# A change to a kernel

A Trainium2 kernel in raw Bass. Each change is traced through the code before it is run; then its result is given, and at the end why.

## The inputs

From the reference program:

~~~python
kernel_name = 'mk_audio_tower_d1_tok_audfeat256_r4_011a84'
~~~

The reference program's inputs, by name, type and shape:

~~~text
x: float32 [8, 375, 64]
L0_tok_l_in_w: float32 [192, 64]
L0_tok_l_in_b: float32 [192]
L0_tok_l_out_w: float32 [64, 64]
L0_tok_l_out_b: float32 [64]
L0_tok_ln1_g: float32 [64]
L0_tok_ln1_b: float32 [64]
L0_tok_ff_w1: float32 [256, 64]
L0_tok_ff_b1: float32 [256]
L0_tok_ff_w2: float32 [64, 256]
L0_tok_ff_b2: float32 [64]
L0_tok_ln2_g: float32 [64]
L0_tok_ln2_b: float32 [64]
L0_tok_m_in_w: float32 [192, 64]
L0_tok_m_in_b: float32 [192]
L0_tok_m_out_w: float32 [64, 64]
L0_tok_m_out_b: float32 [64]
L0_attn_W_Q: float32 [64, 64]
L0_attn_W_K: float32 [64, 64]
L0_attn_W_V: float32 [64, 64]
L0_ffn_Wq_pk: float32 [64, 512]
L0_ffn_pk_keys: float32 [2, 64, 8, 32]
L0_ffn_Wq: float32 [64, 512]
L0_ffn_keys_table: float32 [32768, 64]
L0_ffn_values_table: float32 [32768, 64]
L0_ffn_Wo: float32 [512, 64]
~~~

## The kernel

This version passes the check below. Parts that the changes do not touch are left out, as marked.

~~~python
from contextlib import ExitStack
import concourse.bass as bass
from concourse import mybir
import numpy as np
ALU = mybir.AluOpType
ACT = mybir.ActivationFunctionType
AX = mybir.AxisListType
F32 = mybir.dt.float32
F32R = mybir.dt.float32r
F16 = mybir.dt.float16
BF16 = mybir.dt.bfloat16
B, L, D = 8, 375, 64
NPAIR = B // 2
# ... lines 14 to 19 left out
H = 8
DH = D // H
# ... lines 22 to 29 left out
NCH = NKEY * NKEY // 128
# ... lines 31 to 36 left out
for _n, _w in (("dft", XCH * 2 * NF), ("pe", S), ("eye", 128), ("mean", 128), ("batch_head", 2 * H), ("rot", 128),
# ... lines 38 to 51 left out
def audio_tower(nc, consts, xrows, xcols, weights, biases, pkw, wq, wo, tables, out):
    with ExitStack() as ctx:
# ... lines 54 to 66 left out
        wf = sb("wf", [128, 2, H + 1, 2, NKEY])
# ... lines 68 to 71 left out
        retention_and_keys(nc, ps, hT, x2T, epst, cst, const, weight, wf, sel, eyeb, causb, wq, wo, tables, out)
def token_mixer(nc, ps, hT, const, weight, bias, epst, cst, wts, bia, consts, xrows, xcols, weights, biases,
                pkw, wf, sel, eyeb, causb):
    with ExitStack() as ctx:
        def sb(name, shape, dt=F32):
            return ctx.enter_context(nc.sbuf_tensor(name, shape, dt))
        def sem(name):
            return ctx.enter_context(nc.semaphore(name))
        pkw_sb = sb("pkw_sb", [DKEY, 2, H, 128])
        s_load, wf_zeroed, wf_mm, wf_ready, cast_done = sem("s_load"), sem("wf_zeroed"), sem("wf_mm"), sem("wf_ready"), sem("cast_done")
# ... lines 82 to 89 left out
        qz = sb("qz", [128, 2, H, S])
# ... lines 91 to 93 left out
        heads = sb("heads", [128, H])
# ... lines 95 to 110 left out
        om = sb("om", [128, NPAIR, 2 * H])
# ... lines 112 to 116 left out
        s_const, s_dft, s_sel, s_x, s_xT, s_w = sem("s_const"), sem("s_dft"), sem("s_sel"), sem("s_x"), sem("s_xT"), sem("s_w")
        dft_done, sq_done, power_done, amp_done = sem("dft_done"), sem("sq_done"), sem("power_done"), sem("amp_done")
        last_done, src_done = sem("last_done"), sem("src_done")
        qk_mm, v_mm, q_ready, k_ready, v_ready = sem("qk_mm"), sem("v_mm"), sem("q_ready"), sem("k_ready"), sem("v_ready")
        qz_ready, score_done, max_done, bo_mm = sem("qz_ready"), sem("score_done"), sem("max_done"), sem("bo_mm")
        oz_ready = sem("oz_ready")
        heads_step = sem("heads_step")
        exp_done, ptr_done, pt0_ready, pt1_ready = sem("exp_done"), sem("ptr_done"), sem("pt0_ready"), sem("pt1_ready")
        rz_ready, bo_ready, pv_done, oT_ready = sem("rz_ready"), sem("bo_ready"), sem("pv_done"), sem("oT_ready")
        proj_mm, res_done = sem("proj_mm"), sem("res_done")
        mean_mm, cen_done, sqr_done, var_mm, rstd_done, norm_done, ln_done = (
            sem("mean_mm"), sem("cen_done"), sem("sqr_done"), sem("var_mm"), sem("rstd_done"), sem("norm_done"), sem("ln_done"))
        ff1_mm, relu_done, ff2_mm = sem("ff1_mm"), sem("relu_done"), sem("ff2_mm")
        kv2_mm, q2_mm, kv2_ready, q2_ready, q2z_ready = sem("kv2_mm"), sem("q2_mm"), sem("kv2_ready"), sem("q2_ready"), sem("q2z_ready")
        s2_mm, soft2, p2_mm, p2T_ready, o2_mm, om_done, o2_ready, tau_mm = (
            sem("s2_mm"), sem("soft2"), sem("p2_mm"), sem("p2T_ready"), sem("o2_mm"), sem("om_done"), sem("o2_ready"), sem("tau_mm"))
        plus_done, tau_step, win_step, tsum_step, mix_done = sem("plus_done"), sem("tau_step"), sem("win_step"), sem("tsum_step"), sem("mix_done")
        warm_done, zero_done, vz_zeroed, vz_ready, log_done = sem("warm_done"), sem("zero_done"), sem("vz_zeroed"), sem("vz_ready"), sem("log_done")
# ... lines 135 to 138 left out
        with nc.Block() as block:
# ... lines 140 to 158 left out
            def _(pool):
# ... lines 160 to 177 left out
                def divide_by_sums(p, qt):
# ... lines 179 to 181 left out
                    for g in range(4):
                        hf, at = g % 2, 32 * g
                        a = nc.gpsimd.tensor_tensor(oT[at:at + 32, p, q0:q0 + m], oz[at:at + 32, qt, hf, 0:m], rz[at:at + 32, qt, 0:m], ALU.mult)
# ... lines 185 to 203 left out
            def _(pe):
# ... lines 205 to 249 left out
                def keep_busy(bank, count):
                    for _ in range(count):
                        nc.tensor.matmul(ps[:, bank, 0:2 * S], weight("q1"), src[:, two[0], :], start=True, stop=True)
# ... lines 253 to 277 left out
                keep_busy(5, 4)
# ... lines 279 to 282 left out
                keep_busy(5, 3)
# ... lines 284 to 297 left out
                for g in range(2):
                    pe.wait_ge(oT_ready, (NPAIR + 2, 2 * NPAIR + 2)[g])
                    nc.tensor.matmul(ps[:, 4 + g, 0:2 * S], weight("o1"), oT[:, two[g], :], start=True, stop=True).then_inc(proj_mm, 1)
                    if g == 0:
                        keep_busy(5, 2)
                    pe.wait_ge(res_done, g + 1)
                    nc.tensor.matmul(ps[:, g, 0:2 * S], const("mean"), x1[:, two[g], :], start=True, stop=True).then_inc(mean_mm, 1)
                    if g == 0:
                        keep_busy(5, 3)
# ... lines 307 to 309 left out
                keep_busy(6, 4)
# ... lines 311 to 326 left out
                keep_busy(6, 4)
# ... lines 328 to 348 left out
                for p in range(NPAIR):
                    for kt, (k0, kn) in enumerate(QT):
                        mm = nc.tensor.matmul(ps[:, 5, 2 * H * p:2 * H * (p + 1)], vt[0:kn, kt, 128 * p:128 * p + 128],
                                              p2T[0:kn, kt, 32 * p:32 * p + 2 * H], start=(kt == 0), stop=(kt == 1))
# ... lines 353 to 356 left out
                for k in range(2):
                    for h in range(H):
                        mm = nc.tensor.matmul(ps[0:64, k, 64 * h:64 * h + 64], pkw_sb[:, k, h, 0:64], pkw_sb[:, k, h, 64:128], start=True, stop=True)
                    mm.then_inc(wf_mm, 1)
                keep_busy(7, 9)
            @block.scalar
            def _(act):
# ... lines 364 to 400 left out
                def invert_sums(p, qt):
                    m = QT[qt][1]
                    act.wait_ge(oz_ready, 2 * p + (qt + 2))
                    for g in range(4):
                        hf, at, sums = g % 2, 32 * g, 32 * (g + 1 - 2 * (g % 2))
                        a = nc.scalar.activation(rz[at:at + 32, qt, 0:m], oz[sums:sums + 32, qt, hf, 0:m], ACT.Ln)
# ... lines 407 to 442 left out
                for k in range(2):
                    act.wait_ge(wf_mm, k + 1)
                    fused = ps[0:64, k, :].rearrange("p (h x) -> p h x", h=H)
                    nc.scalar.activation(wf[0:64, 0, 0:H, k, :], fused, ACT.Copy).then_inc(wf_ready, 1)
                    nc.scalar.activation(wf[64:128, 1, 0:H, k, :], fused, ACT.Copy).then_inc(wf_ready, 1)
            @block.vector
            def _(dve):
# ... lines 450 to 463 left out
                V.memset(wf[0:64, 0, H, :, :], 0.0).then_inc(wf_zeroed, 1)
                V.memset(wf[0:64, 1, :, :, :], 0.0).then_inc(wf_zeroed, 1)
                V.memset(wf[64:128, 1, H, :, :], 0.0).then_inc(wf_zeroed, 1)
# ... lines 467 to 496 left out
                V.tensor_tensor(heads[:, :], const("batch_head")[:, 0:H], const("batch_head")[:, H:2 * H], ALU.add).then_inc(heads_step, 1)
# ... lines 498 to 534 left out
                V.tensor_tensor(q2z[:, :, 0:2 * H], q2[:, :, None].to_broadcast([128, NPAIR, 2 * H]),
                                const("batch_head")[:, None, :].to_broadcast([128, NPAIR, 2 * H]), ALU.mult).then_inc(q2z_ready, 1)
# ... lines 537 to 548 left out
                V.tensor_tensor(om[:, :, :], ps[:, 5, 0:2 * H * NPAIR].rearrange("p (a h) -> p a h", a=NPAIR),
                                const("batch_head")[:, None, :].to_broadcast([128, NPAIR, 2 * H]), ALU.mult).then_inc(om_done, 1)
# ... lines 551 to 572 left out
                        V.tensor_scalar(tsum[:, 0, :], tau[:, 0, :], 1.0, None, ALU.add).then_inc(tsum_step, 1)
                    else:
                        dve.wait_ge(tsum_step, k)
                        V.scalar_tensor_tensor(tsum[:, k, :], tau[:, k, :], 1.0, tsum[:, k - 1, :], ALU.add, ALU.mult).then_inc(tsum_step, 1)
                    width = L - 2 * n + 1
                    frm = xT if k == 0 else win[:, (k - 1) % 2]
                    if k > 0:
                        dve.wait_ge(win_step, NPAIR * k)
                    for p in range(NPAIR):
                        V.scalar_tensor_tensor(win[:, k % 2, p, 0:width], frm[:, p, 0:width], tau[:, k, p:p + 1],
                                               frm[:, p, n:n + width], ALU.mult, ALU.add).then_inc(win_step, 1)
                dve.wait_ge(tsum_step, 5)
                V.reciprocal(tsum[:, 5, :], tsum[:, 4, :]).then_inc(tsum_step, 1)
                dve.wait_ge(tsum_step, 6)
                dve.wait_ge(win_step, 5 * NPAIR)
                for p in range(NPAIR):
                    V.tensor_scalar(hT[:, p, :], win[:, 0, p, 0:LOUT], tsum[:, 5, p:p + 1], None, ALU.mult).then_inc(mix_done, 1)
def retention_and_keys(nc, ps, hT, x2T, epst, cst, const, weight, wf, sel, eyeb, causb, wq, wo, tables, out):
    with ExitStack() as ctx:
        def sb(name, shape, dt=F32):
            return ctx.enter_context(nc.sbuf_tensor("k_" + name, shape, dt))
        def sem(name):
            return ctx.enter_context(nc.semaphore("k_" + name))
        NDC = NCH // 2
        WINDOW = (0, 2, 3, 1)
        STEPS = 6 + 6 + 6 + 1 + 3 + 3 + 3
        SPLIT = (1, 3)
        SPLITS = [d for d in range(NDC) if d % 4 in SPLIT]
        NSPLIT = len(SPLITS)
        NPART = 2 * NSPLIT // 8
        FIRST_ROW = (2, 6)
        RING, SPLIT_RING = 8, 4
        LEAD = 5
        MID0, MID1 = 6, 7
        tab = sb("tab", [128, 2, NCH, 128])
        tab_high = sb("tab_high", [128, 2, 2 * NSPLIT, 128], F32R)
        tab_low = sb("tab_low", [128, 2, 2 * NSPLIT, 128], F32R)
        wqh = sb("wqh", [128, 2, 128])
        wos = sb("wos", [128, H, D])
        y = sb("y", [128, B, NT, D])
        xs = sb("xs", [64, 2, LOUT])
        sS = sb("sS", [128, NT, 2, NKEY])
        rp = sb("rp", [128, NT, 2, NKEY])
        top = sb("top", [128, NT, 2, TOPK])
        cand = sb("cand", [128, NT, NCAND])
        rc = sb("rc", [128, NT, NCAND])
        fin = sb("fin", [128, NT, TOPK])
        small = sb("small", [128, 5, NT])
        MX, AM, FLOOR, DT, EDT = range(5)
        off = sb("off", [128, NT])
        ecs = sb("ecs", [128, NT, NCAND])
        zs = sb("zs", [128, NT])
        gain = sb("gain", [128, 2, NT])
        aS = sb("aS", [128, NT, 5, 32])
        spl = sb("spl", [128, NT, 5, 2, 32], F16)
        XW = 352
        X = sb("X", [128, 2, 4, XW], F16)
        W = sb("W", [128, RING, 2, LOUT])
        W_high = sb("W_high", [128, SPLIT_RING, 2, LOUT], F32R)
        W_low = sb("W_low", [128, SPLIT_RING, 2, LOUT], F32R)
        gains = sb("gains", [128, LOUT])
        kv = sb("kv", [128, LOUT])
        vw = sb("vw", [128, NT, D])
        qT = sb("qT", [128, 2, LOUT])
        qs = sb("qs", [64, LOUT])
        P = cst[:, CONST["cos"][0]:CONST["decay"][1]].rearrange("p (t s) -> p t s", t=NT)
        nmax = sb("nmax", [128, NT])
        zz = sb("zz", [128, NT])
        rz = sb("rz", [128, NT])
        PT = cst[:, CONST["sel"][0]:CONST["sel"][0] + NT * LOUT].rearrange("p (t s) -> p t s", t=NT)
        def pairs_of(t):
            return t.rearrange("p r k s -> p (r k) s")
        cen, sqr, rstd, rcos = [pairs_of(W[:, 2 * k:2 * k + 2, :, :]) for k in range(4)]
        raw = W[:, 0:4, :, :].rearrange("p (w r) k s -> p w (r k) s", w=2)
        spare = tab[:, 1, :, :].rearrange("p c d -> p (c d)")
        rqk = spare[:, 0:2 * NPAIR * LOUT].rearrange("p (w a s) -> p w a s", w=2, a=NPAIR)
        rv = y[:, :, :, :].rearrange("p b t d -> p (b t d)").rearrange("p (t n) -> p t n", t=NT)
# ... lines 650 to 655 stand in the diff
        zeroed, bank_zeroed, y_mm0, y_ready0 = sem("zeroed"), sem("bank_zeroed"), sem("y_mm0"), sem("y_ready0")
        mean_mm, cen_done, sqr_done, var_mm, log_done, rlog_done, ln_done = (
            sem("r_mean_mm"), sem("r_cen"), sem("r_sqr"), sem("r_var_mm"), sem("r_log"), sem("r_rstd"), sem("r_ln"))
        raw_mm, raw_ready, rot_mm, cos_done, sin_done, rot_ready = (
            sem("r_raw_mm"), sem("r_raw_ready"), sem("r_rot_mm"), sem("r_cos"), sem("r_sin"), sem("r_rot"))
        v_mm, v_ready, score_mm, dec_ready, ret_mm, ret_done = (
            sem("r_v_mm"), sem("r_v_ready"), sem("r_score_mm"), sem("r_dec"), sem("r_ret_mm"), sem("r_ret"))
        xs_ready, sim_mm, sim_ready, top_step, cand_step, mx_ready, floor_step, thr_step, rel_ready, ecs_ready, z_step, z_done, rz_z, gain_ready = (
            sem("xs_ready"), sem("sim_mm"), sem("sim_ready"), sem("top_step"), sem("cand_step"), sem("mx_ready"), sem("floor_step"), sem("thr_step"), sem("rel_ready"),
            sem("ecs_ready"), sem("z_step"), sem("z_done"), sem("rz_z"), sem("gain_ready"))
        a_ready, clamped, low_step, high_ready, x_even, x_odd = (
            sem("a_ready"), sem("clamped"), sem("low_step"), sem("high_ready"), sem("x_even"), sem("x_odd"))
        log_mm, e_done, w_done, main_done = sem("log_mm"), sem("e_done"), sem("w_done"), sem("main_done")
        q_second, qs_ready = sem("q_second"), sem("qs_ready")
        gains_mm, gains_ready, kv_ready, vw_mm, vw_ready, q_mm, qT_ready = (
            sem("gains_mm"), sem("gains_ready"), sem("kv_ready"), sem("vw_mm"), sem("vw_ready"), sem("q_mm"), sem("qT_ready"))
        s_mm, nmax_done, p_done, rz_ready, pn_ready, pt_mm, pt_ready, pt1_ready = (
            sem("s_mm"), sem("nmax_done"), sem("p_done"), sem("prz_ready"), sem("pn_ready"), sem("ppt_mm"),
            sem("ppt_ready"), sem("pt1_ready"))
        y_mm, y_done, last_mm = sem("y_mm"), sem("y_done"), sem("last_mm")
        AHEAD = {q_mm: 1, gain_ready: 1, main_done: 8, y_done: 1}
        def ahead(s):
            return AHEAD[s]
        def wait_alone(eng, s, value):
            eng.wait_ge(s, value)
            eng.sem_inc(passed, 1)
        def split_at(d):
            return SPLITS.index(d)
        def split_before(d, back):
            k = split_at(d) - back
            return SPLITS[k] if k >= 0 else SPLITS[k + NSPLIT] - NDC
        def part_of(t, slot, pair, half):
            if isinstance(pair, int):
                at = (2 * pair + half) * NPART
                return t[:, slot, at:at + NPART, :]
            return t[:, slot, bass.ds(pair * (2 * NPART) + half * NPART, NPART), :]
        def rows_of(slot, pair, half):
            first = FIRST_ROW[half]
            if isinstance(pair, int):
                return tab[:, slot, 8 * pair + first:8 * pair + first + NPART, :]
            return tab[:, slot, bass.ds(pair * 8 + first, NPART), :]
        def score_area(t, pj):
            return ((4 + pj, 0), (4 + pj, 128), (MID1, 0))[t]
        def value_area(t):
            return ((MID0, NT * 128), (MID0, NT * 128 + 64), (MID1, LOUT))[t]
        def sim_bank(n):
            return 5 if isinstance(n, int) and n == 0 else MID0
        def rounds(eng, body):
            with eng.Fori(0, H // 2) as hh:
                for slot in range(2):
                    body.head(hh, slot)
                    with eng.Fori(0, NPAIR) as pair:
                        for par in range(2):
                            g = hh * 8 + pair + 4 * slot
                            i = hh * 16 + pair * 2 + (8 * slot + par)
                            body.item(i, slot, par, g, pair)
# ... lines 712 to 729 stand in the diff
                    sync.dma_start(xs[:, par, :], x2T[64 * par:64 * par + 64, 1, :]).then_inc(xs_ready, 16)
                sync.wait_ge(zeroed, 9)
                sync.dma_start(qT[64:128, 1, :], qs[:, :]).then_inc(q_second, 16)
                def turn_scores(n, par):
                    wait_alone(sync, low_step, n + 1)
                    for odd, done in ((0, x_even), (1, x_odd)):
                        for t, (t0, m) in enumerate(TT):
                            rows = -(-m // 16) * 16
                            sync.dma_start_transpose(X[:, par, odd::2, t0:t0 + rows],
                                                     spl[0:rows, t, odd:odd + 4, :, :].rearrange("p b x j -> p (b x j)")).then_inc(done, 16)
                turn_scores(0, 0)
                sync.wait_ge(ret_mm, NPAIR)
                class Body:
                    @staticmethod
# ... lines 744 to 753 stand in the diff
                                sync.dma_start(xs[:, b, :], x2T[64 * b:64 * b + 64, bass.ds((pair + 2) % NPAIR, 1), :].rearrange("p a s -> p (a s)")).then_inc(xs_ready, 16)
                        if par == 0:
                            wait_alone(sync, s_mm, i + 1)
                            wait_alone(sync, qs_ready, g + 1)
                            sync.dma_start(qT[64:128, 1, :], qs[:, :]).then_inc(q_second, 16)
                rounds(sync, Body)
                sync.wait_ge(xs_ready, 32 * (H * NPAIR + 1))
                sync.wait_ge(q_second, 16 * (H * NPAIR + 1))
                sync.wait_ge(x_even, 48 * (H * B + 1))
                sync.wait_ge(x_odd, 48 * (H * B + 1))
            @block.tensor
            def _(pe):
                mm_, tr_ = nc.tensor.matmul, nc.tensor.transpose
                eye = const("eye")
                for p in range(NPAIR):
                    nc.tensor.matmul(ps[:, p, 0:LOUT], const("mean"), hT[:, p, :], start=True, stop=True).then_inc(mean_mm, 1)
                for p in range(NPAIR):
                    pe.wait_ge(sqr_done, p + 1)
                    nc.tensor.matmul(ps[:, 4 + p, 0:LOUT], const("mean"), sqr[:, p, :], start=True, stop=True).then_inc(var_mm, 1)
                def second_mean(p):
                    pe.wait_ge(ret_done, p + 1)
                    if p == 0:
                        pe.wait_ge(sin_done, 2 * NPAIR)
                    nc.tensor.matmul(ps[:, 4, 0:LOUT], const("mean"), hT[:, p, :], start=True, stop=True).then_inc(mean_mm, 1)
                def second_variance(p):
                    pe.wait_ge(sqr_done, NPAIR + p + 1)
                    if p == 1:
                        pe.wait_ge(sim_ready, 1)
                    if p > 1:
                        pe.wait_ge(log_done, NPAIR + p)
                    nc.tensor.matmul(ps[:, 5, 0:LOUT], const("mean"), sqr[:, p, :], start=True, stop=True).then_inc(var_mm, 1)
                for w in range(2):
                    for p in range(NPAIR):
                        pe.wait_ge(ln_done, p + 1)
                        if w == 1:
                            pe.wait_ge(log_done, NPAIR)
                        nc.tensor.matmul(ps[:, 4 * w + p, 0:LOUT], weight(("rq", "rk")[w]), x2T[:, p, :],
                                         start=True, stop=True).then_inc(raw_mm, 1)
                for w in range(2):
                    for p in range(NPAIR):
                        pe.wait_ge(raw_ready, NPAIR * w + p + 1)
                        nc.tensor.matmul(ps[:, 4 * w + p, 0:LOUT], const("rot"), raw[:, w, p, :],
                                         start=True, stop=True).then_inc(rot_mm, 1)
                for t, (t0, n) in enumerate(TT):
                    pe.wait_ge(sin_done, t + 1)
                    for p in range(NPAIR):
                        mm = nc.tensor.matmul(ps[0:n, t, 128 * p:128 * p + 128], x2T[:, p, t0:t0 + n], weight("rv"),
                                              start=True, stop=True)
                    mm.then_inc(v_mm, 1)
                pe.wait_ge(sin_done, 4)
                for _ in range(4):
                    mm_(ps[:, 3, 0:LOUT], const("mean"), x2T[:, 0, :], start=True, stop=True)
                def retention_scores(p):
                    pe.wait_ge(rot_ready, NPAIR + p + 1)
                    if p == 0:
                        pe.wait_ge(v_ready, NT)
                        pe.wait_ge(sin_done, 2 * NPAIR)
                    for t, (t0, n) in enumerate(TT):
                        if p > 0 and t < 2:
                            pe.wait_ge(dec_ready, 2 * NT * (p - 1) + (2, 6)[t])
                        for b2 in range(2):
                            rows = slice(64 * b2, 64 * b2 + 64)
                            mm = nc.tensor.matmul(ps[0:n, 2 * b2 + SBANK[t], SCOL[t]:SCOL[t] + LOUT - t0], rqk[rows, 1, p, t0:t0 + n],
                                                  rqk[rows, 0, p, t0:LOUT], start=True, stop=True)
                            if t != 1:
                                mm.then_inc(score_mm, 1)
                def mix(p):
                    if p >= 2:
                        pe.wait_ge(ret_done, p - 1)
                    for t, (t0, n) in enumerate(TT):
                        pe.wait_ge(dec_ready, 2 * NT * p + 2 * t + 2)
                        for b2 in range(2):
                            mm = nc.tensor.matmul(ps[64 * b2:64 * b2 + 64, 6 + p % 2, t0:LOUT],
                                                  rv[0:n, t, 128 * p + 64 * b2:128 * p + 64 * b2 + 64],
                                                  dec[p % 2][0:n, b2, DCOL[t]:DCOL[t] + LOUT - t0], start=(t == 0), stop=(t == NT - 1))
                    mm.then_inc(ret_mm, 1)
# ... lines 830 to 847 left out
                def table_sum(i, slot, par, d):
                    sums = ps[:, 4 + par, 0:LOUT]
                    if d not in SPLITS:
                        at = 8 * WINDOW[d // 4] + 2 * (d % 4)
                        pe.wait_ge(w_done, i * NDC + (d + 1))
                        for k in range(2):
                            mm = mm_(sums, tab[:, slot, at + k, :], W[:, d % RING, k, :], start=(d == 0 and k == 0),
                                     stop=(d == NDC - 1 and k == 1))
                    else:
                        q = split_at(d)
                        at = 2 * (WINDOW[d // 4] * len(SPLIT) + SPLIT.index(d % 4))
                        pe.wait_ge(high_done, i * NSPLIT + (q + 1))
                        for k in range(2):
                            for t in (tab_high, tab_low):
                                mm_(sums, t[:, slot, at + k, :], W_high[:, q % SPLIT_RING, k, :],
                                    start=(d == 0 and k == 0 and t is tab_high), stop=False)
                        pe.wait_ge(low_done, i * NSPLIT + (q + 1))
                        for k in range(2):
                            mm = mm_(sums, tab_high[:, slot, at + k, :], W_low[:, q % SPLIT_RING, k, :], start=False,
# ... lines 867 to 874 left out
                def queries(i, slot, pair, pj):
                    wait_alone(pe, kv_ready, i + 1)
                    mm_(ps[:, 4 + pj, 0:LOUT], wqh[:, slot, :], x2T[:, bass.ds(pair, 1), :].rearrange("p a s -> p (a s)"),
                        start=True, stop=True).then_inc(q_mm, 1)
                def project_values(t, head):
                    t0, m = TT[t]
                    bank, c0 = value_area(t)
                    rhs = wos[0:64, head, :] if isinstance(head, int) else wos[0:64, bass.ds(head, 1), :].rearrange("p a d -> p (a d)")
                    return mm_(ps[0:m, bank, c0:c0 + 64], kv[0:64, t0:t0 + m], rhs, start=(bank == MID0), stop=(bank == MID0))
                def causal_mask(t, pj):
                    t0, m = TT[t]
                    bank, c0 = score_area(t, pj)
                    mm_(ps[0:m, bank, c0:c0 + t0 + m], eyeb[0:m, 0:m], causb[0:m, 256 - t0:256 + m], start=(t != 1), stop=False)
                def key_scores(t, pj):
                    t0, m = TT[t]
                    bank, c0 = score_area(t, pj)
                    return mm_(ps[0:m, bank, c0:c0 + t0 + m], qT[64:128, pj, t0:t0 + m], kv[64:128, 0:t0 + m], start=False, stop=(t > 0))
                def similarities(t, par, head):
                    t0, m = TT[t]
                    return mm_(ps[0:m, MID0, 128 * t:128 * t + 128], xs[:, par, t0:t0 + m],
                               wf[0:64, 0, bass.ds(head, 1), :, :].rearrange("p a b k -> p (a b) k"), start=True, stop=True)
                def attention_scores(i, pj, pairs, head, following=None):
                    if pj == 0:
                        pe.wait_ge(qT_ready, pairs + 1)
                    else:
                        if not isinstance(pairs, int):
                            pe.wait_ge(qT_ready, pairs + 1)
                            pe.wait_ge(qs_ready, pairs + 1)
                        pe.wait_ge(q_second, pairs * 16 + 16)
                    if following is not None:
                        pe.wait_ge(sim_ready, i + 2)
                        wait_alone(pe, xs_ready, pairs * 32 + 32)
                    wait_alone(pe, kv_ready, i + 1)
                    for t in range(NT):
                        causal_mask(t, pj)
                    key_scores(0, pj)
                    project_values(2, head).then_inc(last_mm, 1)
                    key_scores(1, pj)
                    project_values(0, head)
                    project_values(1, head).then_inc(vw_mm, 1)
                    pe.wait_ge(last_mm, i + 1)
                    key_scores(2, pj).then_inc(s_mm, 1)
                    if following is not None:
                        for t in range(NT):
                            mm = similarities(t, *following)
                        mm.then_inc(sim_mm, 1)
                def turn_probabilities(i, pj):
                    pe.wait_ge(p_done, i * 3 + 3)
                    pe.wait_ge(vw_ready, i + 1)
                    for kt, (k0, kn) in enumerate(TT):
                        bank, c0 = ((MID1, 0), (4 + pj, 0), (MID1, LOUT))[kt]
                        for t, (t0, m) in enumerate(TT):
                            if t >= kt:
                                mm = tr_(ps[0:kn, bank, c0 + t0 - k0:c0 + t0 - k0 + m], P[0:m, t, k0:k0 + kn], eye[0:m, 0:m])
                    mm.then_inc(pt_mm, 1)
                def attention_output(i):
                    pe.wait_ge(pt_ready, i + 1)
                    pe.wait_ge(pt1_ready, i + 1)
                    for t, (t0, m) in enumerate(TT):
                        for kt, (k0, kn) in enumerate(TT[:t + 1]):
                            mm = mm_(ps[0:m, MID1, 64 * t:64 * t + 64], PT[0:kn, kt, t0 - k0:t0 - k0 + m], vw[0:kn, kt, :],
                                     start=(kt == 0), stop=(kt == t))
                    mm.then_inc(y_mm, 1)
                pe.wait_ge(ln_done, NPAIR + 1)
                def keep_busy(count):
                    for _ in range(count):
                        mm_(ps[:, 3, 0:LOUT], const("mean"), x2T[:, 0, :], start=True, stop=True)
                first_similarities(0)
                mix(3)
                pe.wait_ge(zeroed, 9)
                pe.wait_ge(ret_done, 3)
                first_similarities(1)
                keep_busy(3)
                second_mean(1)
                pe.wait_ge(ret_done, NPAIR)
                for t, (t0, m) in enumerate(TT):
                    for p in range(NPAIR):
                        mm = tr_(ps[0:m, t, 128 * p:128 * p + 128], hT[:, p, t0:t0 + m], eye)
                    mm.then_inc(y_mm0, 1)
                second_variance(1)
                second_mean(2)
                keep_busy(2)
                second_variance(2)
# ... lines 958 to 964 stand in the diff
                    if d >= 2:
                        pe.wait_ge(w_done, d - 1)
                    if d == 4:
                        pe.wait_ge(x_odd, 48)
                    log_weights(0, 0, d)
                pe.wait_ge(bank_zeroed, 1)
                pe.wait_ge(s_wo, 16)
# ... lines 972 to 978 stand in the diff
                        nj = 1 - par
                        for d in range(NDC):
                            pe.wait_ge(w_done, i * NDC + (d + LEAD - 1))
                            if d + LEAD < NDC:
                                log_weights(i, par, d + LEAD)
                            else:
                                if d + LEAD == NDC:
                                    pe.wait_ge(x_even, i * 48 + 96)
                                if d + LEAD - NDC == NDC // 4:
                                    pe.wait_ge(x_odd, i * 48 + 96)
                                log_weights(i + 1, nj, d + LEAD - NDC)
                            table_sum(i, slot, par, d)
                            if d == 1:
                                spread_gains(i, nj)
                            if d == 5:
                                if par == 0:
                                    queries(i, slot, pair, nj)
                            if d == 7:
                                attention_scores(i, nj, g, g // 4 if par else ((g + 31) // 4) % 8, (par, (g + 1) // 4))
                            if d == 11:
                                turn_probabilities(i, nj)
                            if d == 13:
                                attention_output(i)
                rounds(pe, Body)
                n = H * B
                spread_gains(n, 1)
                attention_scores(n, 1, H * NPAIR, H - 1)
                turn_probabilities(n, 1)
                attention_output(n)
            @block.scalar
            def _(act):
                A = nc.scalar.activation
                def squares(k, p):
                    act.wait_ge(cen_done, NPAIR * k + p + 1)
                    A(sqr[:, p, :], cen[:, p, :], ACT.Square).then_inc(sqr_done, 1)
                def logarithm(k, p):
                    act.wait_ge(var_mm, NPAIR * k + p + 1)
                    A(rstd[:, p, :], ps[:, 5 if k else 4 + p, 0:LOUT], ACT.Ln, bias=epst[:, :]).then_inc(log_done, 1)
                def deviation(k, p):
                    act.wait_ge(log_done, NPAIR * k + p + 1)
                    A(rstd[:, p, :], rstd[:, p, :], ACT.Exp, scale=-0.5).then_inc(rlog_done, 1)
                for p in range(NPAIR):
                    squares(0, p)
                for p in range(NPAIR):
                    logarithm(0, p)
                for p in range(NPAIR):
                    deviation(0, p)
                for w in range(2):
                    for p in range(NPAIR):
                        act.wait_ge(raw_mm, NPAIR * w + p + 1)
                        A(raw[:, w, p, :], ps[:, 4 * w + p, 0:LOUT], ACT.Copy).then_inc(raw_ready, 1)
                for t, (t0, n) in enumerate(TT):
                    act.wait_ge(v_mm, t + 1)
                    A(rv[0:n, t, :], ps[0:n, t, :], ACT.Copy).then_inc(v_ready, 1)
                def copy_similarities(n):
                    act.wait_ge(sim_mm, n + 1)
                    if not isinstance(n, int) or n > 0:
                        act.wait_ge(a_ready, n * 2)
                    A(sS[:, 0:2, :, :], ps[:, sim_bank(n), 0:256], ACT.Copy)
                    A(sS[0:88, 2, :, :], ps[0:88, sim_bank(n), 256:384], ACT.Copy).then_inc(sim_ready, 1)
                def candidate_weights(n):
                    act.wait_ge(rel_ready, n + 1)
                    A(ecs[:, :, :], ecs[:, :, :], ACT.Exp)
                    act.wait_ge(thr_step, n * 2 + 2)
                    A(small[:, EDT, :], small[:, DT, :], ACT.Exp).then_inc(ecs_ready, 1)
                def high_part(n):
                    act.wait_ge(clamped, n * 2 + 2)
                    if not isinstance(n, int):
                        act.wait_ge(x_even, n * 48)
                        act.wait_ge(x_odd, n * 48)
                    A(spl[:, :, :, 0, :], aS[:, :, :, :], ACT.Copy).then_inc(high_ready, 1)
                def exponentials(i, d):
                    act.wait_ge(main_done, i * NDC + (d - RING + 1 + ahead(main_done)))
                    act.wait_ge(log_mm, i * NDC + (d + 1))
                    A(W[:, d % RING, :, :], ps[:, 2 * (d % 2):2 * (d % 2) + 2, 0:LOUT], ACT.Exp).then_inc(e_done, 1)
                def weights_high(i, d):
                    act.wait_ge(main_done, i * NDC + (split_before(d, SPLIT_RING) + 1 + ahead(main_done)))
# ... lines 1056 to 1062 stand in the diff
                    act.wait_ge(gains_mm, i + 1)
                    A(gains[:, :], ps[:, MID1, 0:LOUT], ACT.Copy).then_inc(gains_ready, 1)
                def copy_projected_values(i):
                    act.wait_ge(vw_mm, i + 1)
                    act.wait_ge(nmax_done, i * 3 + 3)
                    A(vw[:, 0:2, :], ps[:, MID0, NT * 128:NT * 128 + 128], ACT.Copy)
                    A(vw[0:88, 2, :], ps[0:88, MID1, LOUT:LOUT + 64], ACT.Copy).then_inc(vw_ready, 1)
                def copy_queries(g):
                    act.wait_ge(q_mm, g + (1 + ahead(q_mm)))
                    A(qT[64:128, 0, :], ps[64:128, 5, 0:LOUT], ACT.Copy, scale=D ** -0.5).then_inc(qT_ready, 1)
                def probabilities(i, pj, t):
                    act.wait_ge(nmax_done, i * 3 + 3)
                    m, (bank, c0) = TT[t][1], score_area(t, pj)
                    A(P[0:m, t, 0:TT[t][0] + m], ps[0:m, bank, c0:c0 + TT[t][0] + m], ACT.Exp, bias=nmax[0:m, t:t + 1],
                      accum_out=zz[0:m, t:t + 1]).then_inc(p_done, 1)
                def copy_turned_probabilities(i):
                    act.wait_ge(pt_mm, i + 1)
                    A(PT[:, 0, :], ps[:, MID1, 0:LOUT], ACT.Copy)
                    A(PT[0:88, 2, 0:88], ps[0:88, MID1, LOUT:LOUT + 88], ACT.Copy).then_inc(pt_ready, 1)
                for pair in range(NPAIR):
                    for half in range(2):
                        table_high(0, 1, pair, half)
                squares(1, 0)
                logarithm(1, 0)
                deviation(1, 0)
                act.wait_ge(zeroed, 9)
                copy_similarities(0)
                squares(1, 1)
                logarithm(1, 1)
                deviation(1, 1)
                squares(1, 2)
                high_part(0)
                candidate_weights(0)
                copy_similarities(1)
                logarithm(1, 2)
                deviation(1, 2)
                for t, (t0, m) in enumerate(TT):
                    act.wait_ge(y_mm0, t + 1)
                    A(y[0:m, :, t, :], ps[0:m, t, :].rearrange("p (b d) -> p b d", b=B), ACT.Copy).then_inc(y_ready0, 1)
                squares(1, 3)
                logarithm(1, 3)
                deviation(1, 3)
                act.wait_ge(ln_done, 2 * NPAIR)
                for d in range(LEAD):
                    exponentials(0, d)
                for d in range(LEAD - 2):
                    if d in SPLITS:
                        weights_high(0, d)
                class Body:
                    @staticmethod
                    def head(hh, slot):
                        pass
                    @staticmethod
                    def item(i, slot, par, g, pair):
                        nj = 1 - par
                        for d in range(NDC):
                            if d + LEAD < NDC:
                                exponentials(i, d + LEAD)
                            else:
                                exponentials(i + 1, d + LEAD - NDC)
                            if d == 6 and par == 0:
                                copy_queries(g)
                            if (d + LEAD - 2) % NDC in SPLITS:
                                if d + LEAD - 2 < NDC:
                                    weights_high(i, d + LEAD - 2)
                                else:
                                    weights_high(i + 1, d + LEAD - 2 - NDC)
                            if d == 2:
                                copy_gains(i)
                            if d == 5:
                                candidate_weights(i + 1)
                            if d == 6:
                                high_part(i + 1)
                            if d == 8:
                                copy_similarities(i + 2)
                            if d == 9:
                                copy_projected_values(i)
# ... lines 1140 to 1143 left out
                            if d == 11:
                                table_high(1 - slot, i // 16 + (1 + slot), pair, par)
                rounds(act, Body)
                n = H * B
# ... lines 1148 to 1157 left out
            def _(pool):
# ... lines 1159 to 1219 left out
                def table_low(slot, head, pair, half):
                    pool.wait_ge(tab_high_ready, head * 8 + (pair * 2 + (half + 1)))
                    G.tensor_tensor(part_of(tab_low, slot, pair, half), rows_of(slot, pair, half),
                                    part_of(tab_high, slot, pair, half).bitcast(F32), ALU.subtract).then_inc(tab_low_ready, 1)
                for pair in range(NPAIR):
                    for half in range(2):
                        table_low(0, 0, pair, half)
# ... lines 1227 to 1241 left out
                class Body:
                    @staticmethod
                    def head(hh, slot):
                        pass
                    @staticmethod
                    def item(i, slot, par, g, pair):
                        for d in range(NDC):
# ... lines 1249 to 1270 left out
                            if d == 12:
                                table_low(1 - slot, i // 8 + 1, pair, par)
                rounds(pool, Body)
            @block.vector
            def _(dve):
                V = nc.vector
                V.memset(wqh[0:64, :, 0:64], 0.0).then_inc(zeroed, 1)
                V.memset(wqh[64:128, :, 64:128], 0.0).then_inc(zeroed, 1)
# ... lines 1279 to 1382 left out
                def add_output(i, b):
                    dve.wait_ge(y_mm, i + 1)
                    for t, (t0, m) in enumerate(TT):
                        o = y[0:m, b, t, :] if isinstance(b, int) else y[0:m, bass.ds(b, 1), t, :].rearrange("p a d -> p (a d)")
# ... lines 1387 to 1418 left out
                class Body:
                    @staticmethod
                    def head(hh, slot):
                        pass
                    @staticmethod
                    def item(i, slot, par, g, pair):
                        nj = 1 - par
                        for d in range(NDC):
# ... lines 1427 to 1458 left out
                            if d == 14:
                                largest_score(i + 2)
                                add_output(i, pair * 2 if par else ((pair + 3) % 4) * 2 + 1)
                rounds(dve, Body)
                n = H * B
# ... lines 1464 to 1468 left out
def _constants():
# ... lines 1470 to 1486 left out
    put("batch_head", (p[:, None] // DH == np.arange(2 * H)[None, :]).astype(np.float32))
# ... lines 1488 to 1514 left out
def _arrays(i):
# ... lines 1516 to 1537 left out
    wpk = np.asarray(i["L0_ffn_Wq_pk"]).reshape(D, 2, H, DKEY).transpose(3, 1, 2, 0)
    pk = np.asarray(i["L0_ffn_pk_keys"]).transpose(3, 0, 2, 1)
    a["pkw"] = np.concatenate([wpk, pk], 3).reshape(DKEY, 16 * 128)
    a["wq"] = np.asarray(i["L0_ffn_Wq"]).reshape(D, H, D)
    a["wo"] = np.asarray(i["L0_ffn_Wo"]).reshape(H, D, D).transpose(1, 0, 2)
    tab = np.concatenate([np.asarray(i["L0_ffn_values_table"]), np.asarray(i["L0_ffn_keys_table"])], 1)
    tab = tab.reshape(H, 2, 8, 4, 2, 32, 128)
    a["tables"] = tab.transpose(0, 3, 5, 4, 1, 2, 6).reshape(H, 128, NCH, 128)
# ... lines 1546 to 1558 left out
~~~

## The check

Each version is built for the chip and then run in the instruction-level simulator with its race detector on. The run must end, and the outputs must be finite and agree with the reference within bounds. A version can fail by a data race, a semaphore race, a deadlock, NaN or inf, wrong values, a read of memory that it has not written, or a refusal by the build. The simulator fills memory that was never written with NaN and refuses most reads of bytes that still belong to an earlier tile.

## Change 1, to the kernel above

~~~diff
--- before.py
+++ after.py
@@ -650,6 +650,7 @@
         SBANK, SCOL, DCOL = (0, 1, 1), (0, 0, 216), (0, 344, 560)
         dec = [t.rearrange("p (b n) -> p b n", b=2) for t in (spare[:, 2 * NPAIR * LOUT:2 * NPAIR * LOUT + 1296],
                                                               cst[:, CONST["sel"][0]:CONST["sel"][0] + 1296])]
+        s_wq = [sem("s_wq0"), sem("s_wq1")]
         s_tab, tab_high_ready, tab_low_ready = [sem("s_tab0"), sem("s_tab1")], sem("tab_high_ready"), sem("tab_low_ready")
         high_done, low_done = sem("high_done"), sem("low_done")
         s_wo, s_out, passed = sem("s_wo"), sem("s_out"), sem("passed")
@@ -712,18 +713,24 @@
         with nc.Block() as block:
             @block.sync
             def _(sync):
-                def load(slot, head):
+                def load_weights(slot, head):
+                    q = wq[:, head, :] if isinstance(head, int) else wq[:, bass.ds(head, 1), :].rearrange("p a d -> p (a d)")
+                    sync.dma_start(wqh[0:64, slot, 64:128], q).then_inc(s_wq[slot], 16)
+                    sync.dma_start(wqh[64:128, slot, 0:64], q).then_inc(s_wq[slot], 16)
+                def load_piece(slot, head, pair, par):
                     if isinstance(head, int):
-                        t, q = tables[head], wq[:, head, :]
+                        at = 8 * pair + 4 * par
+                        sync.dma_start(tab[:, slot, at:at + 4, :], tables[head][:, at:at + 4, :]).then_inc(s_tab[slot], 16)
                     else:
+                        at = bass.ds(pair * 8 + 4 * par, 4)
                         t = tables[bass.ds(head, 1)].rearrange("a p c d -> p (a c) d")
-                        q = wq[:, bass.ds(head, 1), :].rearrange("p a d -> p (a d)")
-                    sync.dma_start(tab[:, slot, :, :], t).then_inc(s_tab[slot], 16)
-                    sync.dma_start(wqh[0:64, slot, 64:128], q).then_inc(s_tab[slot], 16)
-                    sync.dma_start(wqh[64:128, slot, 0:64], q).then_inc(s_tab[slot], 16)
+                        sync.dma_start(tab[:, slot, at, :], t[:, at, :]).then_inc(s_tab[slot], 16)
                 for s, n in AHEAD.items():
                     sync.sem_inc(s, n)
-                load(0, 0)
+                for pair in range(NPAIR):
+                    for half in range(2):
+                        load_piece(0, 0, pair, half)
+                load_weights(0, 0)
                 sync.dma_start(wos[0:64, :, :], wo).then_inc(s_wo, 16)
                 sync.wait_ge(ln_done, NPAIR + 2)
                 for par in range(2):
@@ -744,10 +751,12 @@
                     def head(hh, slot):
                         wait_alone(sync, main_done, hh * (16 * NDC) + (8 * NDC * slot + ahead(main_done)))
                         wait_alone(sync, q_mm, hh * 8 + (4 * slot + ahead(q_mm)))
-                        load(1 - slot, (hh * 2 + (slot + 1)) % H)
+                        load_weights(1 - slot, (hh * 2 + (slot + 1)) % H)
                     @staticmethod
                     def item(i, slot, par, g, pair):
+                        load_piece(1 - slot, (i // 16 * 2 + (slot + 1)) % H, pair, par)
                         turn_scores(i + 1, 1 - par)
+                        wait_alone(sync, s_tab[1 - slot], i // 16 * 128 + pair * 32 + (128 * slot + 16 * par + 16))
                         if par == 1:
                             wait_alone(sync, sim_mm, i + 3)
                             for b in range(2):
@@ -958,7 +967,6 @@
                 second_mean(3)
                 keep_busy(3)
                 second_variance(3)
-                keep_busy(4)
                 pe.wait_ge(y_ready0, NT)
                 pe.wait_ge(x_even, 48)
                 for d in range(LEAD):
@@ -972,7 +980,8 @@
                 class Body:
                     @staticmethod
                     def head(hh, slot):
-                        wait_alone(pe, s_tab[slot], hh * 48 + 48)
+                        wait_alone(pe, s_tab[slot], hh * 128 + 128)
+                        wait_alone(pe, s_wq[slot], hh * 32 + 32)
                         wait_alone(pe, tab_low_ready, hh * 16 + (8 * slot + 8))
                     @staticmethod
                     def item(i, slot, par, g, pair):
@@ -1056,7 +1065,10 @@
                     act.wait_ge(w_done, i * NDC + (d + 1))
                     A(W_high[:, split_at(d) % SPLIT_RING, :, :], W[:, d % RING, :, :], ACT.Copy).then_inc(high_done, 1)
                 def table_high(slot, loads, pair, half):
-                    act.wait_ge(s_tab[slot], loads * 48)
+                    if isinstance(pair, int):
+                        act.wait_ge(s_tab[slot], 128)
+                    else:
+                        act.wait_ge(s_tab[slot], (loads - 1) * 128 + pair * 32 + (16 * half + 16))
                     o, rows = part_of(tab_high, slot, pair, half), rows_of(slot, pair, half)
                     A(o, rows, ACT.Copy).then_inc(tab_high_ready, 1)
                 def copy_gains(i):
~~~

### Trace

**Step 1. Hunks in order.**
- 650: two new semaphores, `s_wq = [sem("s_wq0"), sem("s_wq1")]`.
- 712: `load` becomes `load_weights` (two DMAs into `wqh`, on `s_wq[slot]`) and `load_piece` (four chunks of `tab[:, slot]`, on `s_tab[slot]`). The prologue issues eight pieces, then the weights.
- 744: `head` issues only `load_weights`; each `item` issues one piece and, after `turn_scores`, waits for it.
- 958: one `keep_busy(4)` is removed (PSUM bank 3).
- 972: the PE head waits for `s_tab[slot]` at `hh * 128 + 128` and `s_wq[slot]` at `hh * 32 + 32`.
- 1056: the wait in `table_high` becomes 128, or a count per piece.

**Step 2. Do the pieces cover the table?** `rows_of` takes rows up to `8 * pair + 6 + NPART`. With `SPLIT = (1, 3)` and NDC = 16, NSPLIT is 8 and NPART is 2. The PE's `at = 8 * WINDOW[d // 4] + 2 * (d % 4)`, used for d not in SPLITS, reaches 28, plus k = 1; the rows of `rows_of` end at 8 * 3 + 6 + 2 = 32, and NCH is 32. Pieces start at `8 * pair + 4 * par`: 0, 4, 8, ..., 28, four chunks each. All 32 chunks are written once per round.

**Step 3. Does each high part read its own piece?** Half 0 reads rows 8·pair+2 and +3, in piece par 0 (+0 to +3). Half 1 reads +6 and +7, in piece par 1 (+4 to +7). ScalarE calls `table_high(1 - slot, i // 16 + (1 + slot), pair, par)` in the same item in which sync issues the piece, so slot, pair and par agree.

**Step 4. Counts.** `i = hh * 16 + pair * 2 + (8 * slot + par)`, so `i // 16` is hh.
- hh=0, slot=0, pair=0, par=0: the first piece into slot 1 takes `s_tab[1]` to 16. Sync waits for 0+0+16; ScalarE has loads = 1 and waits for 16.
- hh=0, slot=0, pair=3, par=1: sync waits 96+32 = 128, ScalarE 96+16+16 = 128. PE head for hh=0, slot=1 waits 128. Equal.
- hh=0, slot=1, pair=0, par=0: `s_tab[0]` already holds 128 from the prologue; the piece makes it 144. Sync waits 128+16; ScalarE has loads = 2 and waits 128+16.
- Middle, hh=2, slot=0, pair=1, par=1: `s_tab[1]` held 256 before the round, this is piece 4, so 320. Sync: 256+32+32 = 320. ScalarE: loads 3, 256+32+32 = 320.
- Last, hh=3, slot=1, pair=3, par=1: `s_tab[0]` ends at 128·5 = 640. Sync: 384+96+160 = 640. ScalarE: loads 5, 512+128 = 640.

The head index `(i // 16 * 2 + (slot + 1)) % H` equals the old `(hh * 2 + (slot + 1)) % H`.

**Step 5. Can different increments meet a partial wait?** The Trainium skill's DMA page warns that two DMAs in flight on one semaphore can fill a count early. In the loop, sync waits for piece k before its next item issues piece k+1, so only one is in flight per semaphore. The eight prologue pieces do overlap, but ScalarE and PE first ask for 128, the full total. `s_wq` has two in flight and is only asked for multiples of 32, again the total. Its next load on the same slot follows the `main_done` wait, by which time PE has passed its earlier `s_wq` wait. No partial count is consumed.

**Step 6. Is a piece written over live rows?** `tab[:, 1 - slot]` was last read by PE during the previous group. Sync's head waits for `main_done` at `hh * (16 * NDC) + (8 * NDC * slot + ahead(main_done))`, all sums of earlier items, and every piece follows it in sync's program. Readers on ScalarE and Pool come before PE's `tab_low_ready` wait for that slot, hence before those sums. Rewriting `tab_high` after the piece inherits the same chain. In the first round slot 1 is also `spare` (rqk, dec); `sync.wait_ge(ret_mm, NPAIR)` still stands before the loop.

**Step 7. Pool's read.** `table_low` waits only for `tab_high_ready`, incremented by the ScalarE copy that itself waited for the piece. Both read the same rows, so the DMA is ordered before Pool.

**Step 8. `wqh`.** The reader is `queries` on PE, using `wqh[:, slot]`. The PE head now waits for `s_wq[slot]`: 32 at hh=0 slot 0 (prologue), 32 at hh=0 slot 1 (loaded in head(0,0)), 64 at hh=1 slot 0. Overwriting is held by sync's `q_mm` wait, kept. The table wait no longer covers the weights, yet the new wait does.

**Step 9. Can the later issue make a cycle?** ScalarE at d=11 of item i now needs sync to have entered item i. Sync's item i-1 needs `low_step` i+1, `sim_mm` i+2 (odd i-1) or `s_mm` i and `qs_ready` (even i-1).
- `s_mm` and `sim_mm` come from PE's d=7 of item i-1, which needs `w_done` through d=10, supplied by ScalarE's d=5 exponentials. `sim_ready` i+1 comes from ScalarE's item i-2.
- `high_part(i)` stands at d=6 of ScalarE's item i-1. Pool's low part is left out, but `table_low` at item i-1 depends on a piece issued at the start of sync's item i-1, before its `low_step` wait.
- At a group start sync needs `main_done` for item i-1. PE's d=15 there needs `w_done` up to item i, d=2, whose exponentials ScalarE issued in item i-1.

Every dependency goes backwards in program order. The piece is issued before `turn_scores`, so PE's `x_even` wait at d=11 is not caught in a loop either.

**Step 10. Builder legality.** In the loop `t[:, at, :]` slices a source whose head is already a `bass.ds`, with a second register offset. The destination has one register offset in a free dimension. Shapes are [128, 4, 128] on both sides; dim 0 carries the partitions. `i // 16` was already formed on ScalarE. Nothing printed forbids two offsets.

**Step 11. Removed `keep_busy(4)`.** It carries no wait and no increment and writes bank 3 with values nobody reads. `second_variance(3)` and the `y_ready0` wait keep their own counts. Only pacing changes.

**Step 12. End of kernel.** `load_weights` at hh=3, slot=1 takes `s_wq[0]` to 160, while PE asks at most for 128, so those two DMAs are never awaited. Formerly ScalarE's `loads * 48` = 240 covered them. They were issued before item 56, write `wqh` slot 0, and no later reader or writer of it is printed. No later wait on `s_wq[0]` exists to be confused. The leftover meets no later access or wait on the printed lines, though it is the loosest end.

**Step 13. Weighing.** Coverage, counts, reuse and waits agree at first, middle and last trips. The riskiest new access is the piece DMA into `tab[:, 1 - slot]` inside the items, closed by `wait_alone(sync, main_done, ...)` in `head` and the per-piece wait in `table_high`. Residual risks are the doubly dynamic source and the unawaited last weights. The forecast is a pass.

Verdict before the run: it passes the check (chance of passing: 83 in 100).

### Result

The version passed the check.

## Why change 1 passed

A near version failed with a semaphore race:

~~~text
SemaphoreRace: Activation (I-3595) waits for semaphore $173 k_s_tab0 >= 16, which can be met by SP (I-1853) (incremented it to 16) and also by SP (I-1860) (incremented it to 128): on hardware the wait may pass after either.
~~~

From that version to this one:

~~~diff
--- before.py
+++ after.py
@@ -757,4 +757,5 @@
                         load_piece(1 - slot, (i // 16 * 2 + (slot + 1)) % H, pair, par)
                         turn_scores(i + 1, 1 - par)
+                        wait_alone(sync, s_tab[1 - slot], i // 16 * 128 + pair * 32 + (128 * slot + 16 * par + 16))
                         if par == 1:
                             wait_alone(sync, sim_mm, i + 3)
@@ -1065,5 +1066,8 @@
                     A(W_high[:, split_at(d) % SPLIT_RING, :, :], W[:, d % RING, :, :], ACT.Copy).then_inc(high_done, 1)
                 def table_high(slot, loads, pair, half):
-                    act.wait_ge(s_tab[slot], (loads - 1) * 128 + pair * 32 + (16 * half + 16))
+                    if isinstance(pair, int):
+                        act.wait_ge(s_tab[slot], 128)
+                    else:
+                        act.wait_ge(s_tab[slot], (loads - 1) * 128 + pair * 32 + (16 * half + 16))
                     o, rows = part_of(tab_high, slot, pair, half), rows_of(slot, pair, half)
                     A(o, rows, ACT.Copy).then_inc(tab_high_ready, 1)
~~~

The place most likely to break was the semaphore shared by several table pieces. The message shows the checker's rule for DMA increments such as these: a wait for a count races when an increment that it did not count is ordered neither after the wait nor after the increments that it counted. The Trainium skill's DMA page gives the chip's reason: two DMAs in flight on one semaphore can fill a count early.

The prologue issues eight pieces on `s_tab[0]`, 8 × 16 = 128, with no wait between them. In the near version `table_high(0, 1, 0, 0)` waited for (1 − 1)·128 + 0 + 16 = 16. This matches `k_s_tab0 >= 16`, which I-1853 (to 16) or I-1860 (to 128) could meet. The passing version tests `isinstance(pair, int)` and waits for 128, the sum of all eight, so no partial count is consumed.

Inside the rounds ScalarE still waits per piece. There `wait_alone(sync, s_tab[1 - slot], ...)` makes sync see piece k landed before its next item issues piece k+1. Each value is then reached by one DMA only. The message names the prologue pair; in-loop overlap without that sync wait would likely break the same rule (not run). Before the change, one table DMA and two weight DMAs shared `s_tab[slot]`, and the printed waits asked for whole multiples of 48.

The trace in hindsight. Step 5 decided it: one piece in flight per semaphore in the loop, and a first wait of 128 in the prologue. Step 4's values (16, 128, 144, 320, 640) recount correctly, as do step 12's 160, 128 and 240. Step 9 rested partly on left-out Pool lines, and step 10 closed on the absence of a printed rule. The pass settles, for the builder and simulator, the doubly dynamic source in `t[:, at, :]`, the feared cycle, and the last unawaited `s_wq[0]` loads; it settles nothing about the chip.

To carry over. When one DMA is split into pieces on one semaphore, check that, for each partial count that is waited for, the next piece is issued only after that wait or after the pieces it counts have landed, and that pieces issued together are awaited only by their full total.
